# A change to a kernel

A Trainium2 kernel in Tile. Each change is traced through the code before it is run; then its result is given, and at the end why.

## The inputs

The reference program's inputs, by name, type and shape:

~~~text
x: float32 [6250, 64]
src: int32 [206250]
dst: int32 [206250]
edge_attr_16: float32 [206250, 16]
edge_attr_32: float32 [206250, 32]
L0_gnn_W1: float32 [80, 64]
L0_gnn_b1: float32 [64]
L0_gnn_Wres: float32 [64, 64]
L0_gnn_bres: float32 [64]
L1_gnn_Wq0: float32 [64, 64]
L1_gnn_bq0: float32 [64]
L1_gnn_Wk0: float32 [64, 64]
L1_gnn_bk0: float32 [64]
L1_gnn_Wv0: float32 [64, 64]
L1_gnn_bv0: float32 [64]
L1_gnn_We0: float32 [32, 64]
L1_gnn_Ws0: float32 [64, 64]
L1_gnn_bs0: float32 [64]
L1_gnn_Wq1: float32 [64, 64]
L1_gnn_bq1: float32 [64]
L1_gnn_Wk1: float32 [64, 64]
L1_gnn_bk1: float32 [64]
L1_gnn_Wv1: float32 [64, 64]
L1_gnn_bv1: float32 [64]
L1_gnn_We1: float32 [32, 64]
L1_gnn_Ws1: float32 [64, 64]
L1_gnn_bs1: float32 [64]
L1_gnn_Wq2: float32 [64, 64]
L1_gnn_bq2: float32 [64]
L1_gnn_Wk2: float32 [64, 64]
L1_gnn_bk2: float32 [64]
L1_gnn_Wv2: float32 [64, 64]
L1_gnn_bv2: float32 [64]
L1_gnn_We2: float32 [32, 64]
L1_gnn_Ws2: float32 [64, 64]
L1_gnn_bs2: float32 [64]
L1_gnn_prelu_a: float32 []
~~~

## The kernel

This version passes the check below. Parts that the changes do not touch are left out, as marked.

~~~python
from contextlib import ExitStack
import concourse.bass as bass
import concourse.tile as tile
from concourse import mybir
from concourse.masks import make_identity
from concourse._compat import with_exitstack
F32 = mybir.dt.float32
BF16 = mybir.dt.bfloat16
I32 = mybir.dt.int32
AF = mybir.ActivationFunctionType
OP = mybir.AluOpType
# ... lines 12 to 17 stand in the diff
NP = NB * P
CH = 512
NCH = 404
EP = NCH * CH
T = EP // P
BIG = 1.0e30
LAYERS = 3
HEADS = (2, 2, 1)
WT = 16
WE = WT * P
NW = T // WT
WC = WT // 4
CN = 32
NR = NP + P
ST = 64
GROUPS = [4] * 24 + [2, 1, 1, 1]
GW = [sum(GROUPS[:s]) for s in range(len(GROUPS))]
NS = len(GROUPS)
# ... lines 36 to 41 stand in the diff
def gnn_kernel(ctx: ExitStack, tc: tile.TileContext, x, src_t, dst_t, dst_row, ea16, ea32, eaT16, eaT32, w, out):
# ... lines 43 to 80 stand in the diff
        nc.vector.tensor_reduce(bad[:, WC + 1:], fall, axis=AX.X, op=OP.add)
        span = p.tile([NW, WC + 1], F32, name="span")
        nc.vector.tensor_sub(span[:, :WC], ends[:, 1:], ends[:, :WC])
        nc.vector.tensor_sub(span[:, WC:], ends[:, WC:], ends[:, 0:1])
        nc.vector.tensor_single_scalar(bad[:, :WC], span[:, :WC], float(CN - 1), op=OP.is_gt)
        nc.vector.tensor_single_scalar(bad[:, WC:WC + 1], span[:, WC:], float(P - 1), op=OP.is_gt)
        ones = p.tile([NW, P], F32, name="ones")
        nc.vector.memset(ones, 1.0)
        pb = pp.tile([P, WC, NW], F32, name="pb")
        for c in range(WC):
            nc.tensor.matmul(pb[:, c, :], ends[:, c:c + 1].to_broadcast([NW, P]), ident[:NW, :NW],
                             start=True, stop=True)
        nc.vector.tensor_copy(base, pb.rearrange("p c w -> p w c"))
        nc.vector.tensor_copy(base_i, base[0:1])
        pbad = pp.tile([P, WC + 2], F32, name="pbad")
# ... lines 96 to 129 stand in the diff
        f = cp.tile(shape, F32, name=name)
        nc.vector.tensor_copy(f, i)
        return f
    row = iota([P, P], "row", [[1, P]], 0)
    pidx = iota([P, 1], "pidx", [[0, 1]], 1)
    third_i = cp.tile([P, 1], I32, name="third_i")
    nc.gpsimd.iota(third_i, pattern=[[0, 1]], base=0, channel_multiplier=43)
    nc.vector.tensor_single_scalar(third_i, third_i, 7, op=OP.logical_shift_right)
    third = cp.tile([P, 1], F32, name="third")
    nc.vector.tensor_copy(third, third_i)
    pmod = cp.tile([P, 1], F32, name="pmod")
    for c in range(WC):
        nc.vector.tensor_copy(pmod[c * CN:(c + 1) * CN, :], pidx[:CN, :])
    one = cp.tile([1, P], F32, name="one")
    nc.vector.memset(one, 1.0)
    eps = cp.tile([P, 1], F32, name="eps")
    nc.vector.memset(eps, 1e-5)
    hts = [cp.tile([D + 1, P], F32, name=f"ht{i}") for i in range(2)]
    for t in hts:
# ... lines 149 to 172 stand in the diff
    nc.vector.tensor_sub(step[:, :NW - 1], base[:, 1:, 0], base[:, :NW - 1, 0])
    nc.vector.tensor_scalar(last[:, :NW - 1], step[:, :NW - 1], pidx[:, 0:1], None, op0=OP.is_equal)
    slot = cp.tile([P, NW], F32, name="slot")
    for c in range(WC):
        r = slice(c * CN, (c + 1) * CN)
        nc.vector.tensor_sub(slot[r, :], base[r, :, c], base[r, :, 0])
# ... lines 179 to 185 stand in the diff
                                    op=OP.subtract)
    keep = cp.tile([P, NS, P + 1], BF16, name="keep")
    head = cp.tile([P, NS, P], BF16, name="head")
# ... lines 189 to 244 stand in the diff
            at = first_node(wi, c)
            nc.sync.dma_start(q[:, c, :], qt[l][bass.ds(at, CN)].rearrange("n i f -> (n i) f"))
        return q
    def nodes(wp, mp, acc, wi, F):
        s = wp.tile([P, F], F32, name="sums")
        nc.scalar.copy(s, acc)
        of = wp.tile([P, P], F32, name="of")
        nc.vector.tensor_scalar(of, row, slot[:, wi:wi + 1], None, op0=OP.is_equal)
        pn = mp.tile([P, F], F32, name="pn", tag="m")
        nc.tensor.matmul(pn, of, s, start=True, stop=True)
# ... lines 255 to 303 stand in the diff
                for j in range(8):
# ... lines 305 to 357 stand in the diff
            h = wp.tile([P, D], F32, name="hc")
            nc.vector.tensor_scalar(h, x1, m[:, 0:1], None, op0=OP.add)
            sq = wp.tile([P, D], F32, name="sq")
            v = wp.tile([P, 1], F32, name="v0")
            nc.scalar.activation(sq, h, AF.Square)
# ... lines 363 to 372 stand in the diff
        F = D + H
        C = D // H
        final = l == LAYERS - 1
        group_of = [s for s in range(NS) for _ in range(GROUPS[s])]
        kvs, loaded, als, sm = {}, {}, {}, {}
        state = {"carry": None, "win": None}
        def fetch(c):
# ... lines 380 to 394 stand in the diff
            if k == 0:
                if wi == GW[s]:
                    als[s] = sp.tile([P, H, ST], F32, name="al")
                    if GROUPS[s] * WT < ST:
                        nc.vector.memset(als[s], 0.0)
                if wi + 1 < NW:
# ... lines 401 to 410 stand in the diff
                                 start=True, stop=True)
            both = kv.rearrange("p j (i f) -> p j i f", i=2)
            nc.vector.tensor_add(both, both, pe[:, :, None, :].to_broadcast([P, 4, 2, D]))
            prod = ep.tile([P, 4, D], F32, name="prod")
            nc.vector.tensor_mul(prod, kv[:, :, :D], pq)
            t0 = 4 * (c - GW[s] * WC)
            nc.vector.tensor_reduce(als[s][:, :, t0:t0 + 4].rearrange("p h j -> p j h"),
                                    prod.rearrange("p j (h c) -> p j h c", h=H), axis=AX.X, op=OP.add)
        def rows(s):
            g = sm[s] = {}
            pa = mp.tile([P, P], F32, name="pa", tag="m")
            nc.tensor.transpose(pa[:R, :], als.pop(s).rearrange("p h t -> p (h t)"), ident)
            a = g["a"] = sp.tile([P, P], F32, name="a")
            nc.scalar.copy(a[:R, :], pa[:R, :])
            f = sp.tile([P, P], F32, name="f")
            nc.vector.tensor_tensor_scan(f[:R, :], keep[:R, s, :P], a[:R, :], -BIG, op0=OP.add, op1=OP.max)
            m = g["m"] = sp.tile([P, P], F32, name="m")
            nc.vector.tensor_tensor_scan(m[:R, ::-1], keep[:R, s, P:0:-1], f[:R, ::-1], -BIG, op0=OP.add, op1=OP.max)
        def chain(s):
            g = sm[s]
            m = g["m"]
            pr = mp.tile([1, 4, R], F32, name="pr", tag="m")
            for i, col in enumerate((m[:R, P - 1:], m[:R, 0:1], whole[:R, s:s + 1], new[:R, s:s + 1])):
                nc.tensor.transpose(pr[:, i, :], col, ident[:R, :R])
            r = sp.tile([1, 4, H, ST], F32, name="r")
            nc.scalar.copy(r.rearrange("o i h t -> o (i h t)"), pr.rearrange("o i r -> o (i r)"))
            b = sp.tile([1, 2, H, ST + 1], F32, name="b")
            x = sp.tile([1, 2, H, ST + 1], F32, name="x")
            y = sp.tile([1, 2, H, ST + 1], F32, name="y")
            nc.gpsimd.memset(b, -BIG)
            nc.gpsimd.memset(y[:, 1], -BIG)
            nc.vector.tensor_add(b[:, 0, :, 1:], r[:, 2], r[:, 3])
            nc.vector.tensor_add(b[:, 1, :, :ST - 1], r[:, 2, :, :ST - 1], r[:, 3, :, 1:])
            if s == 0:
                nc.vector.memset(x[:, 0, :, 0:1], -BIG)
# ... lines 446 to 449 left out
            nc.vector.tensor_tensor_scan(flat(y, 0), flat(b, 0), flat(x, 0), -BIG, op0=OP.add, op1=OP.max)
            carry = sp.tile([1, H, 1], F32, name="carry", bufs=3)
            nt = GROUPS[s] * WT
            nc.vector.tensor_copy(carry, y[:, 0, :, nt:nt + 1])
            back = sp.tile([1, H, ST], F32, name="back")
            for h in range(H):
                nc.vector.tensor_tensor_scan(back[:, h, ::-1], b[:, 1, h, ST - 1::-1], r[:, 1, h, ::-1], -BIG,
                                             op0=OP.add, op1=OP.max)
            nc.vector.tensor_add(y[:, 0, :, :ST], y[:, 0, :, :ST], r[:, 3])
            nc.vector.tensor_add(y[:, 1, :, :ST - 1], back[:, :, 1:], r[:, 3, :, 1:])
# ... lines 460 to 468 left out
        def columns(s):
            g = sm[s]
            y, a, m = g["y"], g["a"], g["m"]
            pc = mp.tile([P, 4], F32, name="pc", tag="m")
            for i in range(2):
                for h in range(H):
                    nc.tensor.matmul(pc[h * ST:(h + 1) * ST, i:i + 1], y[:, i, h, :ST], one[:, 0:1],
                                     start=True, stop=True)
            col = sp.tile([P, 4], F32, name="col")
            nc.scalar.copy(col[:R, :2], pc[:R, :2])
            nc.vector.scalar_tensor_tensor(m[:R, :], head[:R, s, :], col[:R, 0:1], m[:R, :], op0=OP.add, op1=OP.max)
            nc.vector.scalar_tensor_tensor(m[:R, :], tail[:R, s, :], col[:R, 1:2], m[:R, :], op0=OP.add, op1=OP.max)
            nc.vector.tensor_sub(a[:R, :], a[:R, :], m[:R, :])
            nc.scalar.activation(a[:R, :], a[:R, :], AF.Exp)
            pa = mp.tile([P, P], F32, name="pt_a", tag="m")
            nc.tensor.transpose(pa[:, :R], a[:R, :], ident[:R, :R])
            e = g["e"] = sp.tile([P, H, ST], F32, name="ex", bufs=4)
            nc.scalar.copy(e.rearrange("p h t -> p (h t)"), pa[:, :R])
            if s > 0:
                ps = mp.tile([P, 4], F32, name="ps", tag="m")
                nc.tensor.matmul(ps[:, :H], one, g["scale"].rearrange("o h x -> o (h x)"), start=True, stop=True)
                sc = g["sc"] = sp.tile([P, H, 1], F32, name="sc", bufs=4)
                nc.scalar.copy(sc.rearrange("p h x -> p (h x)"), ps[:, :H])
        def sums(c):
            wi, k = divmod(c, WC)
            s = group_of[wi]
            g = sm[s]
            if k == 0:
# ... lines 497 to 505 stand in the diff
            e = g["e"][:, :, t0:t0 + 4].rearrange("p h j -> p j h")
            u = ep.tile([P, 4, F], F32, name="u")
            nc.scalar.copy(u[:, :, D:], e)
            nc.vector.tensor_mul(u[:, :, :D].rearrange("p j (h c) -> p j h c", h=H),
                                 kv[:, :, D:].rearrange("p j (h c) -> p j h c", h=H),
                                 e[:, :, :, None].to_broadcast([P, 4, H, C]))
            oh = ep.tile([P, 4, CN], F32, name="oh")
            nc.vector.tensor_tensor(oh, row[:, None, :CN].to_broadcast([P, 4, CN]),
                                    dl[:, wi, 4 * k:4 * k + 4, None].to_broadcast([P, 4, CN]), op=OP.is_equal)
            if k == 1:
                if wi > 0:
                    nc.tensor.matmul(acc[0:1, :], last[:, wi - 1:wi], carried(wi, s, g), start=False, stop=False)
                nc.tensor.matmul(acc[:CN, :], *state["late"], start=False, stop=True)
            for j in range(4):
                if k == 0 and j == 3:
                    state["late"] = oh[:, j, :], u[:, j, :]
                    continue
                nc.tensor.matmul(acc[k * CN:(k + 1) * CN, :], oh[:, j, :], u[:, j, :], start=(j == 0), stop=(j == 3))
            if k == WC - 1:
                done(wi)
        def carried(wi, s, g):
            old = state["win"]
            if wi > GW[s]:
                return old
            win = wp.tile([P, F], F32, name="wins")
            sc = g["sc"]
            nc.vector.tensor_mul(win[:, :D].rearrange("p (h c) -> p h c", h=H),
                                 old[:, :D].rearrange("p (h c) -> p h c", h=H), sc.to_broadcast([P, H, C]))
            nc.vector.tensor_mul(win[:, D:], old[:, D:], sc.rearrange("p h x -> p (h x)"))
            return win
        def done(wi):
            acc, skip = state["acc"], state["skip"]
            win = state["win"] = nodes(wp, mp, acc, wi, F)
            z = wp.tile([P, H], F32, name="z")
            nc.vector.tensor_scalar(z, win[:, D:], 1e-16, None, op0=OP.add)
            nc.vector.reciprocal(z, z)
            hn = wp.tile([P, D], F32, name="hn")
            for h in range(H):
                f = slice(h * C, (h + 1) * C)
                nc.vector.scalar_tensor_tensor(hn[:, f], win[:, f], z[:, h:h + 1], skip[:, 0, f],
                                               op0=OP.mult, op1=OP.add)
            if not final:
                neg = wp.tile([P, D], F32, name="neg")
                nc.vector.tensor_scalar(neg, hn, 0.0, slope[:, 0:1], op0=OP.min, op1=OP.mult)
                nc.vector.scalar_tensor_tensor(hn, hn, 0.0, neg, op0=OP.max, op1=OP.add)
                project(wp, mp, hn, l + 1, wi)
            else:
                nc.vector.tensor_add(hn, hn, skip[:, 1])
# ... lines 554 to 576 left out
    for l in range(LAYERS):
        with tc.tile_pool(name=f"g{l + 1}", bufs=2) as gp, tc.tile_pool(name=f"e{l + 1}", bufs=3) as ep, \
                tc.tile_pool(name=f"s{l + 1}", bufs=2) as sp, tc.tile_pool(name=f"w{l + 1}", bufs=2) as wp, \
                tc.tile_pool(name=f"p{l + 1}", bufs=2, space=PSUM) as pp, \
                tc.tile_pool(name=f"m{l + 1}", bufs=2, space=PSUM) as mp:
# ... lines 582 to 584 left out
def general(ctx: ExitStack, tc, x, src_t, dst_t, dst_row, ea16, ea32, eaT16, eaT32, w, out, ident, w0, wl, slope):
    nc = tc.nc
    cp = ctx.enter_context(tc.tile_pool(name="gconst", bufs=1))
    dr = ctx.enter_context(tc.tile_pool(name="gdram", bufs=1, space=bass.MemoryType.DRAM))
# ... lines 589 to 591 left out
    kvt = dr.tile([NP, 2 * D], F32, name="kvt")
# ... lines 593 to 614 left out
    srci = cp.tile([P, T], I32, name="srci")
    nc.sync.dma_start(srci, src_t)
    xs = cp.tile([P, NB, D], F32, name="xs")
# ... lines 618 to 622 left out
    with tc.tile_pool(name="hist", bufs=2) as hp, tc.tile_pool(name="hist1", bufs=1) as h1, \
            tc.tile_pool(name="histp", bufs=1, space=PSUM) as pp:
# ... lines 625 to 628 left out
        dsti = h1.tile([P, T], I32, name="dsti")
# ... lines 630 to 636 left out
        nc.vector.tensor_single_scalar(hi_i, dsti, 7, op=OP.logical_shift_right)
        nc.vector.tensor_copy(hi, hi_i)
        nc.vector.tensor_single_scalar(lo_i, dsti, 127, op=OP.bitwise_and)
        nc.vector.tensor_copy(lo, lo_i)
        cnt = pp.tile([P, NB], F32, name="cnt")
        TB = 16
        for t0 in range(0, T, TB):
            ol = hp.tile([P, TB, P], BF16, name="ol")
            oh = hp.tile([P, TB, NB], BF16, name="oh")
# ... lines 646 to 669 left out
        none = h1.tile([P, NB], F32, name="none")
        nc.vector.tensor_scalar(none, deg, 0.0, float(1 << 22), op0=OP.is_equal, op1=OP.mult)
        first = h1.tile([P, NB], F32, name="first")
        nc.vector.tensor_sub(first, incl, deg)
        last = h1.tile([P, NB], F32, name="last")
        nc.vector.tensor_scalar(last, incl, -1.0, None, op0=OP.add)
        nc.vector.tensor_scalar(last, last, 0.0, None, op0=OP.max)
        for pos, dest, plain in ((first, starti, flagi), (last, endi, None)):
            at = h1.tile([P, NB], F32, name="at", bufs=2)
# ... lines 679 to 698 left out
        after = h1.tile([P, T], I32, name="after")
# ... lines 700 to 702 left out
        nc.vector.tensor_tensor(fallen, falls, after, op=OP.is_gt)
        nfall = h1.tile([P, 1], F32, name="nfall")
        nc.vector.tensor_reduce(nfall, fallen, axis=AX.X, op=OP.add)
# ... lines 706 to 711 left out
    def layernorm_relu(pool, src, dest):
        m = pool.tile([P, NB], F32, name="ln_m")
        nc.vector.tensor_reduce(m, src, axis=AX.X, op=OP.add)
        nc.vector.tensor_scalar(m, m, 1.0 / D, None, op0=OP.mult)
        nc.vector.tensor_sub(dest, src, m[:, :, None].to_broadcast([P, NB, D]))
        sq = pool.tile([P, NB, D], F32, name="ln_sq")
        nc.vector.tensor_mul(sq, dest, dest)
        v = pool.tile([P, NB], F32, name="ln_v")
        nc.vector.tensor_reduce(v, sq, axis=AX.X, op=OP.add)
# ... lines 721 to 724 left out
        nc.vector.tensor_scalar(dest, dest, 0.0, None, op0=OP.max)
    def project(pool, psum, h, wt, width, dest):
        for b0 in range(0, NB, 4):
            nb = min(4, NB - b0)
            pt = psum.tile([D, 4 * P], F32, name="pr_t")
            for b in range(nb):
                nc.tensor.transpose(pt[:, b * P:(b + 1) * P], h[:, b0 + b, :], ident)
            hT = pool.tile([D + 1, 4 * P], F32, name="hT", bufs=3)
            nc.vector.memset(hT[D:D + 1, :], 1.0)
            nc.vector.tensor_copy(hT[:D, :nb * P], pt[:, :nb * P])
            for b in range(nb):
                po = psum.tile([P, 4 * D], F32, name="pr_o")
                nc.tensor.matmul(po[:, :width], hT[:, b * P:(b + 1) * P], wt, start=True, stop=True)
                nc.scalar.copy(dest[:, b0 + b, :], po[:, :width])
    hn = cp.tile([P, NB, D], F32, name="hn")
    with tc.tile_pool(name="n0", bufs=1) as pool:
        ar = pool.tile([P, NB, 2 * D], F32, name="ar")
        with tc.tile_pool(name="n0p", bufs=2, space=PSUM) as psum:
# ... lines 743 to 757 left out
    for l in range(LAYERS):
        with tc.tile_pool(name=f"n{l + 1}", bufs=1) as pool:
            pr = pool.tile([P, NB, 4 * D], F32, name="pr")
            with tc.tile_pool(name=f"n{l + 1}p", bufs=2, space=PSUM) as psum:
# ... lines 762 to 766 left out
        with tc.tile_pool(name=f"m{l + 1}", bufs=1) as pool:
# ... lines 768 to 785 left out
    full = N // P
    nc.sync.dma_start(out[:full * P, :].rearrange("(b p) f -> p b f", p=P), xs[:, :full, :])
    nc.sync.dma_start(out[full * P:, :], xs[:N - full * P, full, :])
def sort_edges(tc, dsti, lo_i, hi_i, first, srci, ea16, ea32, es16, es32, order, ident):
    nc = tc.nc
    U = 4
    with tc.tile_pool(name="s1", bufs=1) as sp1, tc.tile_pool(name="s2", bufs=2) as sp, \
            tc.tile_pool(name="s1p", bufs=1, space=PSUM) as pp:
# ... lines 794 to 805 left out
        with tc.For_i(0, T, U) as t0:
# ... lines 807 to 809 left out
            row = sp.tile([P, U, 2], I32, name="s_row")
# ... lines 811 to 813 left out
            for u in range(U):
# ... lines 815 to 818 left out
                pt = pp.tile([P, P], F32, name="s_t")
# ... lines 820 to 830 left out
                at = sp.tile([P, NB], F32, name="s_at")
                nc.vector.tensor_mul(at, is_hi, pb)
                base = sp.tile([P, 1], F32, name="s_base")
# ... lines 834 to 844 left out
        with tc.For_i(0, T, U) as t0:
            row = sp.tile([P, U, 2], I32, name="o_row")
            nc.sync.dma_start(row, order[bass.ds(t0 * P, U * P), :].rearrange("(t p) c -> p t c", p=P))
            nc.vector.tensor_copy(srci[:, bass.ds(t0, U)], row[:, :, 0])
            at = sp.tile([P, U], I32, name="o_at")
# ... lines 850 to 885 left out
def edges0(tc, qs, ns, eaT, res0, we, ident):
    nc = tc.nc
    with tc.tile_pool(name="g0", bufs=2) as gp, tc.tile_pool(name="e0", bufs=3) as ep, \
            tc.tile_pool(name="e0p", bufs=2, space=PSUM) as pp:
        loaded, st = {}, {}
        def load(g):
            ea = gp.tile([16, G * CH], F32, name="ea0")
            nc.sync.dma_start(ea, eaT[:, g * G * CH:(g + 1) * G * CH])
            q = gp.tile([P, G, 4 * D], F32, name="q0")
            nc.sync.dma_start(q, qs[g * G * CH:(g + 1) * G * CH, :].rearrange("(c p j) f -> p c (j f)", p=P, j=4))
            loaded[g] = ea, q
        def front(c):
            if c % G == 0 and c // G + 1 < NG:
                load(c // G + 1)
            ea, q = loaded[c // G]
            k = c % G
            cs = slice(k * CH, (k + 1) * CH)
            nb = st["nb", c]
# ... lines 904 to 913 left out
            msg = ep.tile([D, CH], F32, name="msg")
# ... lines 915 to 918 left out
        def back(c):
            acc = ep.tile([D, CH], F32, name="acc0")
            nc.vector.tensor_tensor_scan(acc, st.pop(("nb", c)), st.pop(("msg", c)),
                                         0.0 if c == 0 else st["acc", c - 1][:, CH - 1:CH],
                                         op0=OP.mult, op1=OP.add)
            st["acc", c] = acc
            po = pp.tile([P, 4 * D], F32, name="po0")
# ... lines 926 to 938 left out
def edges(tc, qs, ns, kvt, srci, eaT, res, we, hsum, sel, ident):
    nc = tc.nc
    with tc.tile_pool(name="g", bufs=2) as gp, tc.tile_pool(name="e", bufs=3) as ep, \
            tc.tile_pool(name="ep3", bufs=3, space=PSUM) as pp3, tc.tile_pool(name="ep2", bufs=2, space=PSUM) as pp2, \
            tc.tile_pool(name="ep1", bufs=1, space=PSUM) as pp1:
        loaded, kvg, st = {}, {}, {}
        def load(g):
            ea = gp.tile([32, G * CH], F32, name="ea")
# ... lines 947 to 957 left out
        def front(c):
# ... lines 959 to 962 left out
            ea, q = loaded[c // G]
            k = c % G
            cs = slice(k * CH, (k + 1) * CH)
            nb = st.pop(("nb", c))
            if c + 2 < NCH:
                st["nb", c + 2] = flags(nc, ep, ns, c + 2, P)
            kv = kvg.pop(c)
# ... lines 970 to 984 left out
        def mid(c):
            pa = pp2.tile([P, CH], F32, name="pa")
# ... lines 987 to 1003 left out
            acc = ep.tile([P, CH], F32, name="acc")
# ... lines 1005 to 1008 left out
            po = pp1.tile([P, 4 * (D + 2)], F32, name="po")
# ... lines 1010 to 1046 left out
    src_t = given("src_t", by_tile(padded(inputs["src"], EP)))
    dst_t = given("dst_t", by_tile(padded(inputs["dst"], EP, N)))
    dst_row = given("dst_row", np.concatenate([np.zeros(1, inputs["dst"].dtype), padded(inputs["dst"], EP, N)]))
    ea = [padded(inputs["edge_attr_16"], EP), padded(inputs["edge_attr_32"], EP)]
    ea16, ea32 = given("ea16", ea[0]), given("ea32", ea[1])
    eaT16, eaT32 = given("eaT16", ea[0].T), given("eaT32", ea[1].T)
# ... lines 1053 to 1058 left out
~~~

## The check

Each version is built for the chip and then run in the instruction-level simulator with its race detector on. The run must end, and the outputs must be finite and agree with the reference within bounds. A version can fail by a data race, a semaphore race, a deadlock, NaN or inf, wrong values, a read of memory that it has not written, or a refusal by the build. The simulator fills memory that was never written with NaN and refuses most reads of bytes that still belong to an earlier tile. Tile gives a tile its slot at its first write; tiles of one tag take their slots in the order in which the code first writes them, while other ready work may be reordered; a deadlock over slots is found when the kernel is built.

## Change 1, to the kernel above

~~~diff
--- before.py
+++ after.py
@@ -12,6 +12,7 @@
 AX = mybir.AxisListType
 PSUM = bass.MemoryType.PSUM
 SP = mybir.EngineType.SP
+POOL = mybir.EngineType.Pool
 P = 128
 N, E, D = 6250, 206250, 64
 NB = 49
@@ -36,6 +37,8 @@
 assert sum(GROUPS) == NW and max(GROUPS) * WT == ST
 LAG = 18
 AHEAD = 4
+SKIP = 2 * D
+ROW = SKIP + 2 * D
 G = 4
 NG = NCH // G
 @with_exitstack
@@ -43,38 +46,50 @@
     nc = tc.nc
     cp = ctx.enter_context(tc.tile_pool(name="const", bufs=1))
     dr = ctx.enter_context(tc.tile_pool(name="dram", bufs=1, space=bass.MemoryType.DRAM))
-    ident = cp.tile([P, P], F32, name="ident")
-    make_identity(nc, ident)
-    w0 = cp.tile([D + 1, 2 * D], F32, name="w0")
-    nc.sync.dma_start(w0[:D, :D], w["L0_gnn_W1"][:D, :])
-    nc.sync.dma_start(w0[D:D + 1, :D], w["L0_gnn_b1"][None, :])
-    nc.sync.dma_start(w0[:D, D:], w["L0_gnn_Wres"])
-    nc.sync.dma_start(w0[D:D + 1, D:], w["L0_gnn_bres"][None, :])
-    wl = []
-    for l in range(LAYERS):
-        t = cp.tile([D + 1, 4 * D], F32, name=f"wl{l}")
-        for i, s in enumerate("qkvs"):
-            nc.sync.dma_start(t[:D, i * D:(i + 1) * D], w[f"L1_gnn_W{s}{l}"])
-            nc.sync.dma_start(t[D:D + 1, i * D:(i + 1) * D], w[f"L1_gnn_b{s}{l}"][None, :])
-        wl.append(t)
-    slope = cp.tile([P, 1], F32, name="slope")
-    nc.sync.dma_start(slope, w["L1_gnn_prelu_a"][None, :].to_broadcast([P, 1]))
     lrow = dr.tile([EP], BF16, name="lrow")
     starts = dr.tile([EP], BF16, name="starts")
+    q0 = dr.tile([NR, 3, D], BF16, name="q0")
+    rx0 = dr.tile([NR, 2 * D], F32, name="rx0")
     base_i = cp.tile([1, NW, WC], I32, name="base_i")
     base = cp.tile([P, NW, WC], F32, name="base")
-    with tc.tile_pool(name="chk", bufs=1) as p, tc.tile_pool(name="chkp", bufs=1, space=PSUM) as pp:
+    nbad_i = cp.tile([1, 1], I32, name="nbad_i")
+    w0 = cp.tile([D + 1, 2 * D], F32, name="w0")
+    wl = [cp.tile([D + 1, 4 * D], F32, name=f"wl{l}") for l in range(LAYERS)]
+    slope = cp.tile([P, 1], F32, name="slope")
+    ident = cp.tile([P, P], F32, name="ident")
+    with tc.tile_pool(name="chk", bufs=1) as p, tc.tile_pool(name="n0", bufs=1) as pool, \
+            tc.tile_pool(name="n0w", bufs=2) as wp, tc.tile_pool(name="chkp", bufs=1, space=PSUM) as pp, \
+            tc.tile_pool(name="n0p", bufs=2, space=PSUM) as psum:
+        most = slice(0, NW // 16 * 16)
+        rest = slice(NW // 16 * 16, NW)
+        by_window = lambda a: a.rearrange("(w e) -> w e", e=WE)
         cur = p.tile([NW, WE], I32, name="cur")
-        nc.sync.dma_start(cur, dst_row[1:].rearrange("(w e) -> w e", e=WE))
         prev = p.tile([NW, WE], I32, name="prev")
-        nc.scalar.dma_start(prev, dst_row[:EP].rearrange("(w e) -> w e", e=WE))
-        after = p.tile([NW, 1], I32, name="after")
-        nc.sync.dma_start(after[:NW - 1, :], dst_row[1:].rearrange("(w e) -> w e", e=WE)[1:, 0:1])
-        nc.sync.dma_start(after[NW - 1:, :], dst_row[EP:][:, None])
+        for r in (most, rest):
+            nc.sync.dma_start(cur[r], by_window(dst_row[1:])[r])
+            nc.scalar.dma_start(prev[r], by_window(dst_row[:EP])[r])
+        xs = pool.tile([P, NB, D], F32, name="xs")
+        nc.sync.dma_start(xs, x.rearrange("(p b) f -> p b f", b=NB))
+        rx = pool.tile([P, NB, 2 * D], F32, name="rx_n")
+        q = pool.tile([P, NB, 3, D], BF16, name="q0_n")
+        make_identity(nc, ident)
+        nc.scalar.dma_start(w0[:D, :D], w["L0_gnn_W1"][:D, :])
+        nc.scalar.dma_start(w0[D:D + 1, :D], w["L0_gnn_b1"][None, :])
+        nc.scalar.dma_start(w0[:D, D:], w["L0_gnn_Wres"])
+        nc.scalar.dma_start(w0[D:D + 1, D:], w["L0_gnn_bres"][None, :])
+        for l in range(LAYERS):
+            for i, s in enumerate("qkvs"):
+                nc.gpsimd.dma_start(wl[l][:D, i * D:(i + 1) * D], w[f"L1_gnn_W{s}{l}"])
+                nc.gpsimd.dma_start(wl[l][D:D + 1, i * D:(i + 1) * D], w[f"L1_gnn_b{s}{l}"][None, :])
+        nc.gpsimd.dma_start(slope, w["L1_gnn_prelu_a"][None, :].to_broadcast([P, 1]))
         ends = p.tile([NW, WC + 1], F32, name="ends")
         nc.vector.tensor_copy(ends[:, :WC], cur.rearrange("w (c e) -> w c e", e=CH)[:, :, 0])
-        nc.vector.tensor_copy(ends[:, WC:], after)
         nc.vector.memset(ends[0:1, 0:1], 0.0)
+        first = p.tile([NW, 1], F32, name="first")
+        nc.vector.tensor_copy(first, cur[:, 0:1])
+        pa = pp.tile([NW, 1], F32, name="pa")
+        nc.tensor.matmul(pa, ident[:NW, 1:NW + 1], first, start=True, stop=True)
+        nc.vector.scalar_tensor_tensor(ends[:, WC:], ident[:NW, NW - 1:NW], float(N), pa, op0=OP.mult, op1=OP.add)
         bad = p.tile([NW, WC + 2], F32, name="bad")
         fall = p.tile([NW, WE], F32, name="fall")
         nc.vector.tensor_tensor(fall, prev, cur, op=OP.is_gt)
@@ -96,34 +111,81 @@
         nc.tensor.matmul(pbad, ones, bad, start=True, stop=True)
         nbad = p.tile([1, 1], F32, name="nbad")
         nc.vector.tensor_reduce(nbad, pbad[0:1, :], axis=AX.X, op=OP.add)
-        nbad_i = cp.tile([1, 1], I32, name="nbad_i")
         nc.vector.tensor_copy(nbad_i, nbad)
         lb = p.tile([NW, WE], BF16, name="lb")
         for c in range(WC):
             nc.vector.tensor_scalar(lb[:, c * CH:(c + 1) * CH], cur[:, c * CH:(c + 1) * CH], ends[:, c:c + 1], None,
                                     op0=OP.subtract)
-        nc.sync.dma_start(lrow.rearrange("(w e) -> w e", e=WE), lb)
         sb = p.tile([NW, WE], BF16, name="sb")
         nc.vector.tensor_tensor(fall, prev, cur, op=OP.not_equal)
         nc.vector.tensor_scalar(sb, fall, -BIG, None, op0=OP.mult)
-        nc.scalar.dma_start(starts.rearrange("(w e) -> w e", e=WE), sb)
+        for r in (most, rest):
+            nc.sync.dma_start(by_window(lrow)[r], lb[r])
+            nc.sync.dma_start(by_window(starts)[r], sb[r])
+        zero = pool.tile([P, 2 * D], F32, name="zero0")
+        nc.gpsimd.memset(zero, 0.0)
+        nc.gpsimd.dma_start(rx0[NP:, :], zero)
+        zq = pool.tile([P, 3, D], BF16, name="zq0")
+        nc.gpsimd.memset(zq, 0.0)
+        nc.gpsimd.dma_start(q0[NP:], zq)
+        to_q = q0[:NP].rearrange("(p b) i f -> p b i f", b=NB)
+        to_rx = rx0[:NP, :].rearrange("(p b) f -> p b f", b=NB)
+        for g0 in range(0, NB, 12):
+            g1 = NB if g0 + 24 > NB else g0 + 12
+            n = g1 - g0
+            xg = xs[:, g0:g1]
+            m = wp.tile([P, 13], F32, name="ln_m")
+            nc.vector.tensor_reduce(m[:, :n], xg, axis=AX.X, op=OP.add)
+            nc.vector.tensor_scalar(m[:, :n], m[:, :n], 1.0 / D, None, op0=OP.mult)
+            hn = wp.tile([P, 13, D], F32, name="hn0")
+            nc.vector.tensor_sub(hn[:, :n], xg, m[:, :n, None].to_broadcast([P, n, D]))
+            sq = wp.tile([P, 13, D], F32, name="ln_sq")
+            nc.scalar.activation(sq[:, :n], hn[:, :n], AF.Square)
+            v = wp.tile([P, 13], F32, name="ln_v")
+            nc.vector.tensor_reduce(v[:, :n], sq[:, :n], axis=AX.X, op=OP.add)
+            nc.vector.tensor_scalar(v[:, :n], v[:, :n], 1.0 / D, 1e-5, op0=OP.mult, op1=OP.add)
+            nc.scalar.activation(v[:, :n], v[:, :n], AF.Sqrt)
+            nc.vector.reciprocal(v[:, :n], v[:, :n])
+            nc.vector.tensor_mul(hn[:, :n], hn[:, :n], v[:, :n, None].to_broadcast([P, n, D]))
+            for b0 in range(0, n, 4):
+                nb = min(4, n - b0)
+                pt = psum.tile([D, 4 * P], F32, name="pr_t")
+                for b in range(nb):
+                    nc.tensor.transpose(pt[:, b * P:(b + 1) * P], hn[:, b0 + b, :], ident)
+                hT = wp.tile([D + 1, 4 * P], F32, name="hT")
+                nc.gpsimd.memset(hT[D:D + 1, :], 1.0)
+                nc.scalar.activation(hT[:D, :nb * P], pt[:, :nb * P], AF.Relu)
+                po = psum.tile([P, 4, 2 * D], F32, name="pr_o")
+                for b in range(nb):
+                    nc.tensor.matmul(po[:, b, :], hT[:, b * P:(b + 1) * P], w0, start=True, stop=True)
+                b1 = slice(g0 + b0, g0 + b0 + nb)
+                parts(nc, wp, po[:, :nb, :D], q[:, b1])
+                nc.scalar.copy(rx[:, b1, :D], po[:, :nb, D:])
+            nc.gpsimd.tensor_copy(rx[:, g0:g1, D:], xg)
+            nc.sync.dma_start(to_q[:, g0:g1], q[:, g0:g1])
+            nc.sync.dma_start(to_rx[:, g0:g1], rx[:, g0:g1])
     with tc.If(nc.values_load(nbad_i[0:1, 0:1], min_val=0, max_val=2 * EP) == 0) as fits:
-        windows(tc, x, src_t, dst_t, eaT16, eaT32, w, out, ident, w0, wl, slope, lrow, starts, base_i, base)
+        windows(tc, x, src_t, dst_t, eaT16, eaT32, w, out, ident, wl, slope, lrow, starts, q0, rx0, base_i, base)
     with fits.Else():
         general(tc, x, src_t, dst_t, dst_row, ea16, ea32, eaT16, eaT32, w, out, ident, w0, wl, slope)
+def parts(nc, wp, q, dest):
+    k = len(q.shape) - 1
+    at = lambda i: dest[(slice(None),) * k + (i,)]
+    nc.scalar.copy(at(0), q)
+    r = wp.tile(list(q.shape), F32, name="r_part")
+    nc.vector.tensor_sub(r, q, at(0))
+    nc.scalar.copy(at(1), r)
+    nc.vector.tensor_sub(at(2), r, at(1))
 @with_exitstack
-def windows(ctx: ExitStack, tc, x, src_t, dst_t, eaT16, eaT32, w, out, ident, w0, wl, slope, lrow, starts, base_i,
-            base):
+def windows(ctx: ExitStack, tc, x, src_t, dst_t, eaT16, eaT32, w, out, ident, wl, slope, lrow, starts, q0, rx0,
+            base_i, base):
     nc = tc.nc
     cp = ctx.enter_context(tc.tile_pool(name="wconst", bufs=1))
     dr = ctx.enter_context(tc.tile_pool(name="wdram", bufs=1, space=bass.MemoryType.DRAM))
-    qt = [dr.tile([NR, 3, D], BF16, name=f"qt{l}") for l in range(LAYERS + 1)]
-    st = [dr.tile([NR, 2 * D if l == 0 else D], F32, name=f"st{l}") for l in range(LAYERS + 1)]
-    kvt = [None] + [dr.tile([NR, 2 * D], F32, name=f"kvt{l}") for l in range(1, LAYERS + 1)]
-    x1t = dr.tile([NR, D], F32, name="x1t")
+    qt = [q0] + [dr.tile([NR, 3, D], BF16, name=f"qt{l}") for l in range(1, LAYERS + 1)]
+    tab = [None] + [dr.tile([NR, ROW], F32, name=f"tab{l}") for l in range(1, LAYERS + 1)]
     fin = dr.tile([NR, D], F32, name="fin")
     ohd = dr.tile([NW, 3 * CN, WE], BF16, name="ohd")
-    ead = dr.tile([NW, P, WC, P], F32, name="ead")
     def iota(shape, name, pattern, mult):
         i = cp.tile(shape, I32, name=f"{name}_i")
         nc.gpsimd.iota(i, pattern=pattern, base=0, channel_multiplier=mult)
@@ -149,24 +211,23 @@
         nc.vector.memset(t[D:D + 1, :], 1.0)
     for l in range(LAYERS):
         nc.vector.tensor_scalar(wl[l][:, :D], wl[l][:, :D], float(D // HEADS[l]) ** -0.5, None, op0=OP.mult)
-    none = cp.tile([P, 2 * D], F32, name="none")
+    none = cp.tile([P, ROW], F32, name="none")
     nc.gpsimd.memset(none, 0.0)
     for l in range(1, LAYERS + 1):
-        nc.scalar.dma_start(kvt[l][N:NP, :], none[:NP - N, :])
-        nc.scalar.dma_start(kvt[l][NP:, :], none)
-    w0blk = cp.tile([P, 8 * D], F32, name="w0blk")
+        nc.gpsimd.dma_start(tab[l][N:NP, :], none[:NP - N, :])
+        nc.gpsimd.dma_start(tab[l][NP:, :], none)
+    w0blk = cp.tile([P, 4 * D], F32, name="w0blk")
     nc.gpsimd.memset(w0blk, 0.0)
     for j in range(8):
-        nc.scalar.dma_start(w0blk[j * 16:(j + 1) * 16, j * D:(j + 1) * D], w["L0_gnn_W1"][D:, :])
+        nc.scalar.dma_start(w0blk[j * 16:(j + 1) * 16, j % 4 * D:(j % 4 + 1) * D], w["L0_gnn_W1"][D:, :])
     wblk = []
     for l in range(LAYERS):
         t = cp.tile([P, 4 * D], F32, name=f"wblk{l}")
         nc.gpsimd.memset(t, 0.0)
         for j in range(4):
-            nc.scalar.dma_start(t[j * 32:(j + 1) * 32, j * D:(j + 1) * D], w[f"L1_gnn_We{l}"])
+            nc.gpsimd.dma_start(t[j * 32:(j + 1) * 32, j * D:(j + 1) * D], w[f"L1_gnn_We{l}"])
         wblk.append(t)
     srci = cp.tile([P, T], I32, name="srci")
-    nc.sync.dma_start(srci, src_t)
     dl = cp.tile([P, NW, WT], F32, name="dl")
     step = cp.tile([P, NW], F32, name="step")
     last = cp.tile([P, NW], F32, name="last")
@@ -179,7 +240,7 @@
     nc.vector.tensor_scalar(slot, slot, pmod[:, 0:1], None, op0=OP.add)
     with tc.tile_pool(name="dsti", bufs=1) as p:
         dsti = p.tile([P, NW, WT], I32, name="dsti")
-        nc.sync.dma_start(dsti, dst_t.rearrange("p (w t) -> p w t", t=WT))
+        nc.scalar.dma_start(dsti, dst_t.rearrange("p (w t) -> p w t", t=WT))
         for c in range(WC):
             t = slice(c * 4, (c + 1) * 4)
             nc.vector.tensor_tensor(dl[:, :, t], dsti[:, :, t], base[:, :, c:c + 1].to_broadcast([P, NW, 4]),
@@ -189,56 +250,44 @@
     tail = cp.tile([P, NS, P], BF16, name="tail")
     new = cp.tile([P, NS], F32, name="new")
     whole = cp.tile([P, NS], F32, name="whole")
-    def masks():
-        nc.vector.memset(keep, -BIG)
+    zero = cp.tile([P, P], BF16, name="zero")
+    def load_masks():
+        nc.gpsimd.memset(keep, -BIG)
         full = GROUPS.count(ST // WT)
         for h in range(2):
-            nc.sync.dma_start(keep[h * ST:(h + 1) * ST, :full, :P],
-                              starts[:full * ST * P].rearrange("(s r e) -> r s e", r=ST, e=P))
+            nc.scalar.dma_start(keep[h * ST:(h + 1) * ST, :full, :P],
+                                starts[:full * ST * P].rearrange("(s r e) -> r s e", r=ST, e=P))
             for s in range(full, NS):
                 n = GROUPS[s] * WT
-                nc.sync.dma_start(keep[h * ST:h * ST + n, s, :P],
-                                  starts[GW[s] * WE:GW[s] * WE + n * P].rearrange("(r e) -> r e", e=P))
+                nc.scalar.dma_start(keep[h * ST:h * ST + n, s, :P],
+                                    starts[GW[s] * WE:GW[s] * WE + n * P].rearrange("(r e) -> r e", e=P))
         nc.vector.tensor_copy(new, keep[:, :, 0])
         nc.vector.memset(keep[:, :, 0:1], -BIG)
-        zero = cp.tile([P, P], BF16, name="zero")
         nc.vector.memset(zero, 0.0)
         nc.vector.memset(head[:, :, 0:1], 0.0)
         nc.vector.memset(tail[:, :, P - 1:], 0.0)
-        for s in range(NS):
-            nc.vector.tensor_tensor_scan(head[:, s, 1:], zero[:, 1:], keep[:, s, 1:P], 0.0, op0=OP.add, op1=OP.min)
-        for s in range(NS):
-            nc.vector.tensor_tensor_scan(tail[:, s, P - 2::-1], zero[:, 1:], keep[:, s, P - 1:0:-1], 0.0,
-                                         op0=OP.add, op1=OP.min)
-        nc.vector.tensor_copy(whole, head[:, :, P - 1])
-    def first_node(wi, c=0):
-        return nc.values_load(base_i[0:1, wi, c:c + 1], engines=(SP,), min_val=0, max_val=NP,
+    def masks(s):
+        nc.vector.tensor_tensor_scan(head[:, s, 1:], zero[:, 1:], keep[:, s, 1:P], 0.0, op0=OP.add, op1=OP.min)
+        nc.vector.tensor_tensor_scan(tail[:, s, P - 2::-1], zero[:, 1:], keep[:, s, P - 1:0:-1], 0.0,
+                                     op0=OP.add, op1=OP.min)
+    def first_node(wi, c=0, engine=SP):
+        return nc.values_load(base_i[0:1, wi, c:c + 1], engines=(engine,), min_val=0, max_val=NP,
                               skip_runtime_bounds_check_because="a node")
-    def parts(wp, q, dest):
-        k = len(q.shape) - 1
-        at = lambda i: dest[(slice(None),) * k + (i,)]
-        nc.scalar.copy(at(0), q)
-        r = wp.tile(list(q.shape), F32, name="r_part")
-        nc.vector.tensor_sub(r, q, at(0))
-        nc.scalar.copy(at(1), r)
-        nc.vector.tensor_sub(at(2), r, at(1))
-    def project(wp, mp, h, l, wi):
+    def project(wp, mp, h, l, wi, x1=None):
         pt = mp.tile([D, P], F32, name="pt", tag="m")
         nc.tensor.transpose(pt, h, ident)
         ht = hts[wi % 2]
         nc.scalar.copy(ht[:D, :], pt)
         po = mp.tile([P, 4 * D], F32, name="po", tag="m")
         nc.tensor.matmul(po, ht, wl[l], start=True, stop=True)
-        kv = wp.tile([P, 2 * D], F32, name="kv_n")
-        nc.scalar.copy(kv, po[:, D:3 * D])
+        rows = wp.tile([P, ROW], F32, name="rows") if x1 is None else x1
+        nc.scalar.copy(rows[:, :SKIP + D], po[:, D:])
         q = wp.tile([P, 3, D], BF16, name="q_n")
-        parts(wp, po[:, :D], q)
-        skip = wp.tile([P, D], F32, name="skip_n")
-        nc.scalar.copy(skip, po[:, 3 * D:])
-        at = first_node(wi)
-        nc.sync.dma_start(kvt[l + 1][bass.ds(at, P), :], kv)
-        nc.sync.dma_start(qt[l + 1][bass.ds(at, P)], q)
-        nc.sync.dma_start(st[l + 1][bass.ds(at, P), :], skip)
+        parts(nc, wp, po[:, :D], q)
+        e, engine, n = (nc.sync, SP, SKIP + D) if x1 is None else (nc.gpsimd, POOL, ROW)
+        at = first_node(wi, engine=engine)
+        e.dma_start(tab[l + 1][bass.ds(at, P), :n], rows[:, :n])
+        e.dma_start(qt[l + 1][bass.ds(at, P)], q)
     def load_q(pool, l, wi):
         q = pool.tile([3 * CN, WC, D], BF16, name="q")
         for c in range(WC):
@@ -255,49 +304,14 @@
         win = wp.tile([P, F], F32, name="win", bufs=3)
         nc.scalar.copy(win, pn)
         return win
-    with tc.tile_pool(name="n0", bufs=1) as pool, tc.tile_pool(name="n0w", bufs=2) as wp, \
-            tc.tile_pool(name="n0p", bufs=2, space=PSUM) as psum:
-        xs = pool.tile([P, NB, D], F32, name="xs")
-        nc.sync.dma_start(xs, x.rearrange("(b p) f -> p b f", p=P))
-        hn = pool.tile([P, NB, D], F32, name="hn")
-        m = pool.tile([P, NB], F32, name="ln_m")
-        nc.vector.tensor_reduce(m, xs, axis=AX.X, op=OP.add)
-        nc.vector.tensor_scalar(m, m, 1.0 / D, None, op0=OP.mult)
-        nc.vector.tensor_sub(hn, xs, m[:, :, None].to_broadcast([P, NB, D]))
-        sq = pool.tile([P, NB, D], F32, name="ln_sq")
-        nc.scalar.activation(sq, hn, AF.Square)
-        v = pool.tile([P, NB], F32, name="ln_v")
-        nc.vector.tensor_reduce(v, sq, axis=AX.X, op=OP.add)
-        nc.vector.tensor_scalar(v, v, 1.0 / D, 1e-5, op0=OP.mult, op1=OP.add)
-        nc.scalar.activation(v, v, AF.Sqrt)
-        nc.vector.reciprocal(v, v)
-        nc.vector.tensor_mul(hn, hn, v[:, :, None].to_broadcast([P, NB, D]))
-        nc.vector.tensor_scalar(hn, hn, 0.0, None, op0=OP.max)
-        rows = pool.tile([P, NB + 1, 2 * D], F32, name="rows")
-        nc.gpsimd.memset(rows[:, NB, :], 0.0)
-        nc.gpsimd.tensor_copy(rows[:, :NB, D:], xs)
-        q = pool.tile([P, NB + 1, 3, D], BF16, name="q0")
-        nc.gpsimd.memset(q[:, NB], 0.0)
-        for b0 in range(0, NB, 4):
-            nb = min(4, NB - b0)
-            pt = psum.tile([D, 4 * P], F32, name="pr_t")
-            for b in range(nb):
-                nc.tensor.transpose(pt[:, b * P:(b + 1) * P], hn[:, b0 + b, :], ident)
-            hT = wp.tile([D + 1, 4 * P], F32, name="hT")
-            nc.gpsimd.memset(hT[D:D + 1, :], 1.0)
-            nc.scalar.copy(hT[:D, :nb * P], pt[:, :nb * P])
-            po = psum.tile([P, 4, 2 * D], F32, name="pr_o")
-            for b in range(nb):
-                nc.tensor.matmul(po[:, b, :], hT[:, b * P:(b + 1) * P], w0, start=True, stop=True)
-            parts(wp, po[:, :nb, :D], q[:, b0:b0 + nb])
-            nc.vector.tensor_copy(rows[:, b0:b0 + nb, :D], po[:, :nb, D:])
-        nc.sync.dma_start(qt[0].rearrange("(b p) i f -> p b i f", p=P), q)
-        nc.scalar.dma_start(st[0].rearrange("(b p) f -> p b f", p=P), rows)
-    with tc.tile_pool(name="g0", bufs=2) as gp, tc.tile_pool(name="e0", bufs=3) as ep, \
-            tc.tile_pool(name="w0p", bufs=2) as wp, tc.tile_pool(name="e0p", bufs=2, space=PSUM) as pp, \
+    with tc.tile_pool(name="g0", bufs=3) as gp, tc.tile_pool(name="e0", bufs=3) as ep, \
+            tc.tile_pool(name="w0p", bufs=3) as wp, tc.tile_pool(name="e0p", bufs=2, space=PSUM) as pp, \
             tc.tile_pool(name="m0p", bufs=2, space=PSUM) as mp:
-        win = None
-        for wi in range(NW):
+        msgs = [ep.tile([P, WT, D + 1], F32, name=f"msg{i}", bufs=1) for i in range(3)]
+        for t in msgs:
+            nc.gpsimd.memset(t[:, :, D:], 1.0)
+        st = {}
+        def load0(wi):
             if wi % 4 == 0:
                 n = min(4, NW - wi)
                 ea = gp.tile([P, 4, 2, P], F32, name="ea0")
@@ -305,53 +319,66 @@
                     nc.sync.dma_start(
                         ea[j * 16:(j + 1) * 16, :n],
                         eaT16[:, wi * WE:(wi + n) * WE].rearrange("k (w u j e) -> k w u j e", u=2, j=8, e=P)[:, :, :, j])
-            for j in range(4):
-                nc.scalar.dma_start(
-                    ead[wi, j * 32:(j + 1) * 32],
-                    eaT32[:, wi * WE:(wi + 1) * WE].rearrange("k (c j e) -> k c j e", j=4, e=P)[:, :, j])
+                st["ea", wi // 4] = ea
             lb = gp.tile([3 * CN, WE], BF16, name="lb0")
             nc.sync.dma_start(lb, lrow[None, wi * WE:(wi + 1) * WE].to_broadcast([3 * CN, WE]))
             q = load_q(gp, 0, wi)
-            rx = gp.tile([P, 2 * D], F32, name="rx")
-            nc.sync.dma_start(rx, st[0][bass.ds(first_node(wi), P), :])
+            rx = gp.tile([P, 2 * D], F32, name="rx", bufs=5)
+            nc.sync.dma_start(rx, rx0[bass.ds(first_node(wi), P), :])
+            st["in", wi] = lb, q, rx
+        def spread(wi):
+            lb, q, _ = st["in", wi]
+            ea = st["ea", wi // 4]
             ohT = gp.tile([3 * CN, WE], BF16, name="ohT0")
             nc.vector.tensor_scalar(ohT, lb, third[:3 * CN, 0:1], None, op0=OP.is_equal)
             nc.scalar.dma_start(ohd[wi], ohT)
+            pm = pp.tile([P, 2, 2, 4, D], F32, name="pm")
+            for u in range(2):
+                for r in range(2):
+                    h = slice(r * D, (r + 1) * D)
+                    nc.tensor.matmul(pm[:, r, u].rearrange("p j f -> p (j f)"), ea[h, wi % 4, u, :], w0blk[h, :],
+                                     start=True, stop=False)
+            for u in range(2):
+                for r in range(2):
+                    for j in range(4):
+                        t = u * 8 + r * 4 + j
+                        nc.tensor.matmul(pm[:, r, u, j, :], ohT[:, t * P:(t + 1) * P], q[:, t // 4, :],
+                                         start=False, stop=(j == 3))
+            msg = msgs[wi % 3]
+            for r in range(2):
+                nc.scalar.activation(msg.rearrange("p (u r j) f -> p r u j f", u=2, r=2)[:, r, :, :, :D], pm[:, r],
+                                     AF.Relu)
+            oh = ep.tile([P, WT, CN], F32, name="oh0")
+            nc.vector.tensor_tensor(oh, row[:, None, :CN].to_broadcast([P, WT, CN]),
+                                    dl[:, wi, :, None].to_broadcast([P, WT, CN]), op=OP.is_equal)
+            st["oh", wi] = oh
+        def collect(wi):
+            oh, msg = st.pop(("oh", wi)), msgs[wi % 3]
             acc = pp.tile([P, D + 1], F32, name="acc0")
-            late = None
-            for u in range(2):
-                pm = pp.tile([P, 8 * D], F32, name="pm")
-                nc.tensor.matmul(pm, ea[:, wi % 4, u, :], w0blk, start=True, stop=False)
-                for j in range(8):
-                    t = u * 8 + j
-                    nc.tensor.matmul(pm[:, j * D:(j + 1) * D], ohT[:, t * P:(t + 1) * P], q[:, t // 4, :],
-                                     start=False, stop=(j == 7))
-                msg = ep.tile([P, 8, D + 1], F32, name="msg")
-                nc.gpsimd.memset(msg[:, :, D:], 1.0)
-                nc.scalar.activation(msg[:, :, :D], pm.rearrange("p (j f) -> p j f", f=D), AF.Relu)
-                oh = ep.tile([P, 8, CN], F32, name="oh0")
-                nc.vector.tensor_tensor(oh, row[:, None, :CN].to_broadcast([P, 8, CN]),
-                                        dl[:, wi, u * 8:(u + 1) * 8, None].to_broadcast([P, 8, CN]), op=OP.is_equal)
-                if u == 1:
+            late = 3
+            for t in range(WT):
+                c = t // 4
+                if t == late:
+                    continue
+                if t == 8:
                     if wi > 0:
-                        nc.tensor.matmul(acc[0:1, :], last[:, wi - 1:wi], win, start=False, stop=False)
-                    nc.tensor.matmul(acc[:CN, :], *late, start=False, stop=True)
-                for j in range(8):
-                    if u == 0 and j == 3:
-                        late = oh[:, j, :], msg[:, j, :]
-                        continue
-                    c = 2 * u + j // 4
-                    nc.tensor.matmul(acc[c * CN:(c + 1) * CN, :], oh[:, j, :], msg[:, j, :], start=(j % 4 == 0),
-                                     stop=(j % 4 == 3))
-            win = nodes(wp, mp, acc, wi, D + 1)
+                        nc.tensor.matmul(acc[0:1, :], last[:, wi - 1:wi], st["win", wi - 1], start=False, stop=False)
+                    nc.tensor.matmul(acc[:CN, :], oh[:, late, :], msg[:, late, :], start=False, stop=True)
+                nc.tensor.matmul(acc[c * CN:(c + 1) * CN, :], oh[:, t, :], msg[:, t, :], start=(t % 4 == 0),
+                                 stop=(t % 4 == 3))
+            st["acc", wi] = acc
+        def join(wi):
+            st["win", wi] = nodes(wp, mp, st.pop(("acc", wi)), wi, D + 1)
+        def finish(wi):
+            win, (_, _, rx) = st["win", wi], st.pop(("in", wi))
             c = wp.tile([P, 1], F32, name="cnt")
             nc.vector.tensor_scalar(c, win[:, D:], 1.0, None, op0=OP.max)
             nc.vector.reciprocal(c, c)
             h = wp.tile([P, D], F32, name="h0")
             nc.vector.scalar_tensor_tensor(h, win[:, :D], c[:, 0:1], rx[:, :D], op0=OP.mult, op1=OP.add)
-            x1 = wp.tile([P, D], F32, name="x1")
+            rows = wp.tile([P, ROW], F32, name="rows0")
+            x1 = rows[:, ROW - D:]
             nc.vector.scalar_tensor_tensor(x1, h, 0.0, rx[:, D:], op0=OP.max, op1=OP.add)
-            nc.sync.dma_start(x1t[bass.ds(first_node(wi), P), :], x1)
             m = wp.tile([P, 1], F32, name="m0")
             nc.vector.tensor_reduce(m, x1, axis=AX.X, op=OP.add)
             nc.vector.tensor_scalar(m, m, -1.0 / D, None, op0=OP.mult)
@@ -363,10 +390,31 @@
             nc.vector.tensor_reduce(v, sq, axis=AX.X, op=OP.add)
             nc.scalar.activation(v, v, AF.Sqrt, bias=eps[:, 0:1], scale=1.0 / D)
             nc.vector.reciprocal(v, v)
-            hn = wp.tile([P, D], F32, name="hn0")
+            hn = wp.tile([P, D], F32, name="hn1")
             nc.vector.tensor_scalar(hn, h, v[:, 0:1], 0.0, op0=OP.mult, op1=OP.max)
-            project(wp, mp, hn, 0, wi)
-        masks()
+            st["hn", wi] = hn, rows
+        def put(wi):
+            project(wp, mp, st["hn", wi][0], 0, wi, st.pop(("hn", wi))[1])
+        for wi in range(2):
+            load0(wi)
+        nc.sync.dma_start(srci, src_t)
+        load_masks()
+        for wi in range(NW + 4):
+            if wi + 2 < NW:
+                load0(wi + 2)
+            if wi < NW:
+                spread(wi)
+            if 0 <= wi - 2 < NW:
+                join(wi - 2)
+            if 0 <= wi - 1 < NW:
+                collect(wi - 1)
+            if 0 <= wi - 2 < NW:
+                finish(wi - 2)
+            if 0 <= wi - 3 < NW:
+                put(wi - 3)
+            if wi % 2 == 1 and wi // 2 - 2 in range(NS):
+                masks(wi // 2 - 2)
+        nc.vector.tensor_copy(whole, head[:, :, P - 1])
     def attention(l, gp, ep, sp, wp, pp, mp):
         H = HEADS[l]
         R = H * ST
@@ -380,15 +428,21 @@
             t = ep.tile([P, 4, 2 * D], F32, name="kv", bufs=LAG + AHEAD + 2)
             for j in range(4):
                 nc.gpsimd.indirect_dma_start(
-                    out=t[:, j, :], out_offset=None, in_=kvt[l + 1][:, :],
+                    out=t[:, j, :], out_offset=None, in_=tab[l + 1][:, :2 * D],
                     in_offset=bass.IndirectOffsetOnAxis(ap=srci[:, 4 * c + j:4 * c + j + 1], axis=0))
             kvs[c] = t
         def load(wi):
-            ea = gp.tile([P, WC, P], F32, name="ea")
-            nc.sync.dma_start(ea, ead[wi])
+            if wi % 4 == 0:
+                n = min(4, NW - wi)
+                ea = gp.tile([P, 4, WC, P], F32, name="ea")
+                for j in range(4):
+                    nc.sync.dma_start(
+                        ea[j * 32:(j + 1) * 32, :n],
+                        eaT32[:, wi * WE:(wi + n) * WE].rearrange("k (w c j e) -> k w c j e", c=WC, j=4, e=P)[:, :, :, j])
+                loaded["ea", wi // 4] = ea
             ohT = gp.tile([3 * CN, WE], BF16, name="ohT")
             nc.sync.dma_start(ohT, ohd[wi])
-            loaded[wi] = ea, ohT, load_q(gp, l + 1, wi)
+            loaded[wi] = ohT, load_q(gp, l + 1, wi)
         def scores(c):
             wi, k = divmod(c, WC)
             s = group_of[wi]
@@ -401,10 +455,11 @@
                     load(wi + 1)
             if c + AHEAD < NCH:
                 fetch(c + AHEAD)
-            ea, ohT, q = loaded[wi]
+            ohT, q = loaded[wi]
+            ea = loaded["ea", wi // 4]
             kv = kvs[c]
             pe = pp.tile([P, 4, D], F32, name="pe")
-            nc.tensor.matmul(pe.rearrange("p j f -> p (j f)"), ea[:, k, :], wblk[l], start=True, stop=True)
+            nc.tensor.matmul(pe.rearrange("p j f -> p (j f)"), ea[:, wi % 4, k, :], wblk[l], start=True, stop=True)
             pq = pp.tile([P, 4, D], F32, name="pq")
             for j in range(4):
                 nc.tensor.matmul(pq[:, j, :], ohT[:, (4 * k + j) * P:(4 * k + j + 1) * P], q[:, k, :],
@@ -497,9 +552,9 @@
                 state["acc"] = pp.tile([P, F], F32, name="acc")
                 skip = state["skip"] = wp.tile([P, 2, D], F32, name="skip", bufs=3)
                 at = first_node(wi)
-                nc.sync.dma_start(skip[:, 0], st[l + 1][bass.ds(at, P), :])
+                nc.sync.dma_start(skip[:, 0], tab[l + 1][bass.ds(at, P), SKIP:SKIP + D])
                 if final:
-                    nc.sync.dma_start(skip[:, 1], x1t[bass.ds(at, P), :])
+                    nc.sync.dma_start(skip[:, 1], tab[1][bass.ds(at, P), ROW - D:])
             acc = state["acc"]
             kv = kvs.pop(c)
             t0 = 4 * (c - GW[s] * WC)
~~~

### Trace

1. Hunks in order.
   - Constants POOL, SKIP=128, ROW=256.
   - Prologue: `cur`/`prev` loaded in two slices, `after` replaced by matmul `pa`, weights on other queues, node projection moved here (`q0`, `rx0`, pools `n0`, `n0w`, `n0p`), `zero0`/`zq0`.
   - `parts` hoisted.
   - `windows`: `tab` replaces `kvt`/`st`/`x1t`; `ead` gone; `w0blk` folded to 4*D columns; `srci` load moved.
   - Masks split into `load_masks` and `masks(s)`.
   - `project` gains `x1` and the Pool queue.
   - Layer 0 pipelined as `load0`, `spread`, `collect`, `join`, `finish`, `put`; `pm` becomes [P,2,2,4,D].
   - Layers 1 to 3: `ea` per four windows, gathers from `tab[:, :2*D]`, skip and x1 from `tab`.

2. Window ends. NW = 1616/16 = 101; `most` is 0:96 and `rest` 96:101, so all 101 rows are written. `ident[:NW, 1:NW+1]` as lhsT gives pa[m] = first[m+1] for m=0..99. For m=100 the column index is 101, no k below 101 matches, and pa is 0. `ident[:NW, 100:101]` times 6250 adds N there only. The old `after` held `dst_row[EP]`, padded with N. `first` is copied from `cur`, untouched by the memset on `ends`. Equal values.

3. Prologue node loop. `range(0, 49, 12)` gives 0, 12, 24, 36, 48. At 24, 48 > 49 is false, so n=12. At 36, 60 > 49, so g1=49 and n=13, fitting the 13-wide tiles. At 48 n=1, and block 48 is computed again with the same inputs; the repeat writes go to the same tiles and DRAM, which Tile orders. Does the row mapping agree? x is read as `(p b)`, and `to_q`, `to_rx` use `(p b)`. Rows NP to NR come from `zq` and `zero`. Every row is written before `load_q` or `rx` reads it. GpSimd touches only SBUF here. PSUM: `pa`, `pb`, `pbad` take 3 banks, `pr_t` and `pr_o` take 4; 7 of 8.

4. Are `pr_o` groups safe in one bank? Each `po[:, b, :]` is one matmul with start and stop both True, so nothing later adds to a column whose bit was cleared. Data stays. Closed by `start=True, stop=True`.

5. Table layout. `po[:, D:]` is k, v, s into `rows[:, :192]`; x1 sits in 192:256. Gathers read 0:128, skip reads 128:192, final x1 reads `tab[1][..., 192:256]`. `put` writes n=ROW for tab[1]; later layers write 192 columns and nothing reads the rest of tab[2] or tab[3]. Overlapping window writes go on one queue through one DRAM tile, ordered by Tile's dependencies. How the indirect DMA scales its index over the sliced view is a builder matter not printed.

6. Pipeline slots, middle trip wi=50: load0(52), spread(50), join(48), collect(49), finish(48), put(47). `rx` has 5 buffers; load 52 takes the slot of 47, finished at trip 49. `lb0` and `q` with 3 take 49's slot, read in trip 49's spread. `msgs[50%3]` was last read by collect(47) in trip 48. collect(49) reads win 48, made by join(48) just before. `acc0`: collect 49 reuses 47's slot, joined already. `hn1`/`rows0` with 3 hold 48 and 47. First trip: loads 0 and 1 precede, then 2. Last trip wi=104: put is guarded at 101 < 101, false; put(100) ran at 103. No slot cycle.

7. Masks. `masks(s)` runs at odd wi with wi//2-2 in 0..27, so wi = 5..59, all 28. `whole` is copied after the loop, which writes every `head`. `zero` is memset in `load_masks`. Closed.

8. Layer 0 PSUM size. `pm` per partition is 2*2*4*64 = 1024 fp32 = 4096 bytes, two banks; times 2 is 4. `acc0` takes 2, tag `m` 2: 8 banks, exactly 16 KiB. It fits. Row tiles: `ea[h, ...]` for r=0 is rows 0:64 and for r=1 rows 64:128. They write `pm[:, 0]` and `pm[:, 1]`. The r stride is 512 fp32, one bank, so the two row tiles are kept apart.

9. Folded weights. `w0blk` block j sits at rows 16j, columns (j%4)*D. Half r contracts rows 64r..64r+63, giving j = 4r..4r+3 into columns j%4. Edge tile t = u*8 + r*4 + j matches `ohT[:, t*P...]`, `q[:, t//4]` and the rearranged `msg`. Addressing is right.

10. Accumulation in `pm`. Does each group keep its partial sum until the `start=False` matmuls? The u stride is 256 fp32, so `pm[:, r, 0]` and `pm[:, r, 1]` are the two halves of bank r. Issue order for bank 0, wi=0:
   - u=0, r=0, `start=True, stop=False`: bits of bank 0 cleared, columns 0..255 written and set.
   - u=1, r=0, `start=True, stop=False`: the Trainium skill's PSUM page says a first matmul clears the bits of its whole 2 KiB bank on the quadrants it writes, here all four. Bits of 0..255 go clear, data intact; 256..511 are written and set.
   - u=0, r=0, j=0, `start=False`: columns 0..63 find clear bits. By the same page it overwrites instead of adding.

   The same follows for j=1..3, and for bank 1 with r=1. MATMULs complete in program order by that skill's TensorE page, so no schedule of this printed order avoids it.

11. Could anything set the bits again in between? All four edge matmuls are issued before any one-hot matmul, and only TensorE changes bits. The removed code had one bank per u, with one `start=True` over the full bank, so each group stood alone. Here u=0 tiles (t=0..7) keep only the one-hot part, the gathered node term, and lose `edge_attr @ W1`. Tiles 8..15 are right. Message values stay finite through Relu, and this holds in all 101 windows.

12. `acc` for comparison: groups c sit in separate quadrants, and the late matmul to `acc[:CN]` follows starts on quadrant 1 only (t=4..7), before t=8. Quadrant 0's bits survive. Closed by `acc[c * CN:(c + 1) * CN, :]`.

13. Later layers. `ea` is [P,4,4,128] fp32, 8192 bytes, two buffers, 12 KiB growth in total. wi%4 indexing matches the loads; load(wi+1) at wi=3 fills group 1 while group 0 is still held in the other slot. Fine.

14. Weighing: no race, cycle or unwritten read was found. The certain fault is step 10: half of layer 0's messages lack their edge term on every schedule, shifting the mean, x1 and everything downstream by an amount comparable to the messages. The forecast is finite, wrong outputs. The remaining doubt is how closely the simulator models the bank-wide clear.

Verdict before the run: it gives wrong values (chance of passing: 9 in 100).

### Result

The version was refused by the build.

~~~text
AssertionError: indirect_dma_start: the indexed AP [[256, 6400], [1, 128]] (in_ when in_offset is given, out when out_offset is given) must be contiguous. The chip reads each indexed row at base + index * (product of the sizes after the offset axis) and ignores the AP's strides. Index a contiguous view instead, for example flatten the tensor and multiply the indices by the real row stride.
  line 168, in gnn_kernel: windows(tc, x, src_t, dst_t, eaT16, eaT32, w, out, ident, wl, slope, lrow, starts, q0, rx0, base_i, base)
  line 637, in windows: attention(l, gp, ep, sp, wp, pp, mp)
  line 619, in attention: fetch(c)
  line 430, in fetch: nc.gpsimd.indirect_dma_start(
~~~

## Trying a fix

The message refuses the view that `fetch` indexes: `[[256, 6400], [1, 128]]` has NR = 6272 + 128 rows of 128 elements, 256 apart. The chip would multiply an index by 128, while `tab` rows lie ROW = 256 apart. `in_=tab[l + 1][:, :2 * D]` set this off; the old `kvt` rows were 128 wide. Row n's key and value are row 2n of the whole table seen as 12800 rows of 128, so a repair can use that view and doubled indices. Wider gathers would double the 24 `kv` buffers. The other printed table reads are plain DMAs. Behind the refusal lies the fault of step 10: the `start=True` of u=1 clears the bits of u=0 before its one-hot matmuls. Each u must finish its sums before the next u opens.

~~~diff
--- before.py
+++ after.py
@@ -339,5 +339,4 @@
                     nc.tensor.matmul(pm[:, r, u].rearrange("p j f -> p (j f)"), ea[h, wi % 4, u, :], w0blk[h, :],
                                      start=True, stop=False)
-            for u in range(2):
                 for r in range(2):
                     for j in range(4):
@@ -399,4 +398,5 @@
             load0(wi)
         nc.sync.dma_start(srci, src_t)
+        nc.vector.tensor_add(srci, srci, srci)
         load_masks()
         for wi in range(NW + 4):
@@ -429,5 +429,5 @@
             for j in range(4):
                 nc.gpsimd.indirect_dma_start(
-                    out=t[:, j, :], out_offset=None, in_=tab[l + 1][:, :2 * D],
+                    out=t[:, j, :], out_offset=None, in_=tab[l + 1].rearrange("n (i f) -> (n i) f", i=2),
                     in_offset=bass.IndirectOffsetOnAxis(ap=srci[:, 4 * c + j:4 * c + j + 1], axis=0))
             kvs[c] = t
~~~

The view is contiguous, and doubled indices stay below 12800, exact in fp32. In `spread`, both edge matmuls of one u are now followed by its eight one-hot matmuls; the later clear touches bits, not finished sums. No buffer grows. The indexed view now spans columns 192 to 255, unwritten in most rows of tab[2] and tab[3]; only even rows of the view are gathered, but a checker that counts the whole view could object. Space and slot faults hidden by the early refusal also remain possible. Chance of passing: 66 in 100.

The patched version passed the check.

The run confirms that the flattened view and the doubled `srci` build and compute right values in the simulator; the patched version was not run on a chip. The contiguity fault is cured and no buffer grows; the gathers now also wait for the doubling of `srci`. The reordering in `spread` was not tested alone, so it is not proven. "Each u must finish its sums before the next u opens" is too strong: `start=(u == 0)` on the edge matmuls, with `stop` only on the last matmul of each bank, would also keep the partial sums.

## Why change 1 failed

The rule comes from the message: an indexed row is found by the product of the sizes after the offset axis, and the strides of the view play no part. Before the change `kvt` had rows as wide as the indexed view, so the two agreed.

The second fault follows from the Trainium skill's PSUM page: a first matmul clears the written-bits of its whole bank on the quadrants it writes, and leaves the data. A group in that bank that is still open on those quadrants then overwrites its partial sum at its next `start=False` matmul. The removed layer 0 code opened one `pm` group per bank. No run separates this fault from the first.

On a chip. The build refuses this version, so no program exists and nothing reaches a chip.

The trace in hindsight. Step 5 reached the place and left it: "How the indirect DMA scales its index over the sliced view is a builder matter not printed." It took the gathers to read columns 0:128 without settling the scaling. The printed code gave the warning: the diff replaces the whole contiguous `kvt[l + 1][:, :]` by a column slice of a wider table and leaves `srci` unscaled.

Step 14 then ranked wrong values first with no build refusal considered, though a refusal precedes any run.

Steps 10 and 11 stand by the PSUM page. No run shows that fault, since the failing version never built, and the patched version changed the order of those matmuls together with the view. Its pass fits the reading without proving it. The counts of 8 banks in layer 0, 28 masks and 12 KiB of growth recount correctly.

To carry over. When separate DRAM tables are merged into one wider table, check each indirect DMA whose indexed operand became a column slice: its row stride must equal the product of the sizes after the offset axis, or the view must be flattened and the indices scaled.
